# A change to a kernel

A Trainium2 kernel in raw Bass. Each change is traced through the code before it is run; then its result is given, and at the end why.

## The inputs

From the reference program:

~~~python
kernel_name = 'mk_conv_seq_d1_conv_nchw512_r2_243efe'
_drawn_inputs = setup_inputs
def setup_inputs(seed: int=0):
    np.random.seed(seed)
    _w = jnp.asarray
    def _rec_inputs():
        import jax
        import jax.numpy as jnp
        _gk = jax.random.key(seed)
        x = -9.26e-05 + 0.9999 * jax.random.normal(jax.random.fold_in(_gk, 1), (32, 256, 48, 48), jnp.float32)
        return x
    x = _rec_inputs()
    def _L0_conv_setup():
        import jax, jax.numpy as jnp
        import numpy as np
        G = 32
        EPS = 1e-05
        N_ITER = 10
        def isqrt_newton_schulz(A, num_iters):
            B, dim, _ = A.shape
            normA = jnp.linalg.norm(A.reshape(B, -1), axis=1)[:, None, None]
            Y = A / normA
            I = jnp.eye(dim, dtype=A.dtype)[None]
            Z = jnp.broadcast_to(I, A.shape)
            for _ in range(num_iters):
                T = 0.5 * (3.0 * I - Z @ Y)
                Y = Y @ T
                Z = T @ Z
            return Z / jnp.sqrt(normA)
        key = jax.random.key(seed)
        kx, kw, kb = jax.random.split(key, 3)
        x = jax.random.normal(kx, (32, 256, 48, 48), dtype=jnp.float32)
        weight1 = jnp.eye(G, dtype=jnp.float32)[None] + 0.01 * jax.random.normal(kw, (1, G, G), dtype=jnp.float32)
        bias1 = 0.01 * jax.random.normal(kb, (1, G, 1), dtype=jnp.float32)
        return {'x': x, 'weight1': weight1, 'bias1': bias1}
    _L0_conv_all = _L0_conv_setup()
    _L0_conv_in = {k: v for k, v in _L0_conv_all.items() if k in ('weight1', 'bias1')}
    del _L0_conv_all
    return {'x': x, 'L0_conv_weight1': _L0_conv_in['weight1'], 'L0_conv_bias1': _L0_conv_in['bias1']}
def setup_inputs(seed=0):
    import zlib
    import numpy as np
    out = dict(_drawn_inputs(seed))
    spreads = {}
    factors = {'L0_conv_bias1': 5.583}
    for name, (base, spread) in spreads.items():
        noise = np.random.default_rng([zlib.crc32(name.encode()), seed]).standard_normal(out[name].shape)
        drawn = base * np.exp(spread * noise) if base else spread * noise
        out[name] = jnp.asarray(drawn.astype(out[name].dtype))
    for name, factor in factors.items():
        out[name] = (out[name] * factor).astype(out[name].dtype)
    return out
~~~

## The kernel

This version passes the check below. Lines that stand in the diff are not repeated here, as marked.

~~~python
from contextlib import ExitStack
import concourse.bass as bass
from concourse import mybir
FP32 = mybir.dt.float32
FP32R = mybir.dt.float32r
ALU = mybir.AluOpType
ACT = mybir.ActivationFunctionType
AX = mybir.AxisListType
IMAGES, CHANNELS, PIXELS = 32, 256, 48 * 48
G = 32
P = 128
BLOCKS = P // G
HALVES = CHANNELS // P
# ... lines 14 to 36 stand in the diff
    x_v = x.rearrange("n (h p) a b -> n p h (a b)", h=HALVES)
    out_v = out.rearrange("n (h p) a b -> n p h (a b)", h=HALVES)
    ctx = ExitStack()
    with ctx:
        def sb(name, shape, dt=FP32):
            return ctx.enter_context(nc.sbuf_tensor(name, shape, dt))
        def pb(name, shape):
            return ctx.enter_context(nc.psum_tensor(name, shape, FP32))
        def sem(name):
            return ctx.enter_context(nc.semaphore(name))
        xs = [sb(f"image{i}", [P, HALVES, PIXELS]) for i in range(SLOTS)]
        xt = [sb(f"transposed{i}", [P, PIECE]) for i in range(PIECES)]
        parts = [sb(f"parts{i}", [P, 2, PIECE], FP32R) for i in range(IMAGE_PIECES)]
        junk = sb("junk", [P, SHIFT_PIXELS], mybir.dt.bfloat16)
        eye = sb("eye", [P, P])
        eye_col = sb("eye_col", [P, G])
# ... lines 53 to 81 stand in the diff
        y_ps = pb("y_ps", [P, 2, 2 * BANK])
        chain_ps = pb("chain_ps", [P, BANK])
        shift_ps = pb("shift_ps", [P, BANK])
        consts_in = sem("consts_in")
        loaded = [sem(f"loaded{i}") for i in range(SLOTS)]
        stored = [[sem(f"stored{i}_{h}") for h in range(HALVES)] for i in range(SLOTS)]
        eye_ready = sem("eye_ready")
        setup_pool = sem("setup_pool")
        setup_dve = sem("setup_dve")
        consts_ready = sem("consts_ready")
        summed = sem("summed")
        shift_ready = sem("shift_ready")
        shift_copied = sem("shift_copied")
        centred = sem("centred")
        transposed = sem("transposed")
        high_ready = sem("high_ready")
        low_dve = sem("low_dve")
        low_pool = sem("low_pool")
        cov_done = sem("cov_done")
        cov_read = sem("cov_read")
        stats_ready = sem("stats_ready")
        chain_pe = sem("chain_pe")
        chain_dve = sem("chain_dve")
        chain_act = sem("chain_act")
# ... lines 106 to 127 stand in the diff
                sp.dma_start(w_nat[G * b:G * (b + 1), :], weight[0]).then_inc(consts_in, 16)
                sp.dma_start(b_col[G * b:G * (b + 1), :], bias[0]).then_inc(consts_in, 16)
# ... lines 130 to 136 stand in the diff
                        sp.dma_start(xs[n][:, h, :], x_v[bass.ds(SLOTS * r + SLOTS + n, 1), :, h, :].rearrange("o p s -> p (o s)")).then_inc(loaded[n], 16)
        @block.gpsimd
        def _(pool):
            nc.gpsimd.memset(eye[:], 0.0).then_inc(setup_pool, 1)
            pool.wait_ge(setup_pool, 1)
            nc.gpsimd.affine_select(out=eye[:], in_=eye[:], compare_op=ALU.not_equal, fill=1.0, base=0,
                                    pattern=[[-1, P]], channel_multiplier=1).then_inc(eye_ready, 1)
            def low_parts(n):
                for c in range(IMAGE_PIECES):
                    if c % PIECES < POOL_PIECES:
                        pool.wait_ge(high_ready, IMAGE_PIECES * n + c + 1)
                        nc.gpsimd.tensor_tensor(parts[c][:, 1, :], xt[c % PIECES][:], parts[c][:, 0, :].bitcast(FP32),
                                                ALU.subtract).then_inc(low_pool, 1)
            with pool.Fori(0, IMAGES) as n:
# ... lines 151 to 208 stand in the diff
                    act.wait_ge(stored[n][h], 16 * (IMAGES // SLOTS))
        @block.vector
        def _(dve):
            done = [0]
            def then(ins):
                done[0] += 1
                ins.then_inc(setup_dve, 1)
                dve.wait_ge(setup_dve, done[0])
            dve.wait_ge(eye_ready, 1)
            then(nc.vector.memset(blocks[:], 0.0))
            for b in range(BLOCKS):
                rows = slice(G * b, G * (b + 1))
# ... lines 221 to 234 stand in the diff
                     + [low_pool] * POOL_PIECES + [low_dve] * (PIECES - POOL_PIECES))
# ... lines 236 to 274 stand in the diff
                    def link(ins):
                        at[0] += 1
# ... lines 277 to 283 stand in the diff
                                                            op0=ALU.mult, op1=ALU.subtract))
                        link(nc.vector.scalar_tensor_tensor(out=cov[:], in0=neg_cov[:], scalar=-1.0, in1=eps_eye[:],
                                                            op0=ALU.mult, op1=ALU.add))
# ... lines 287 to 293 stand in the diff
                                                            op0=ALU.mult, op1=ALU.add))
# ... lines 295 to 360 stand in the diff
                        nc.tensor.matmul(sums, crossed, mean_col[:], start=False, stop=True)
                        nc.tensor.matmul(chain_ps[rows, C_COV + G:C_COV + G + HALVES], mean_col[:], rests, start=True, stop=True)
                        for h in range(HALVES):
                            ins = nc.tensor.matmul(chain_ps[rows, C_OUTER:C_OUTER + G],
                                                   rests[:, h:h + 1].to_broadcast([P, G]), mean_col[:],
                                                   start=h == 0, stop=h == HALVES - 1)
                    ins.then_inc(chain_pe, 1)
                    return
# ... lines 369 to 442 stand in the diff
    import concourse.bacc as bacc
    from concourse.bass_utils import run_bass_kernel_spmd
    nc = bacc.Bacc("TRN2", target_bir_lowering=False, num_devices=1)
    arrays = {"x": np.ascontiguousarray(x), "weight1": np.ascontiguousarray(L0_conv_weight1),
              "bias1": np.ascontiguousarray(L0_conv_bias1)}
    ins = [nc.dram_tensor(name, a.shape, mybir.dt.from_np(a.dtype), kind="ExternalInput").ap()
           for name, a in arrays.items()]
    out = nc.dram_tensor("y", arrays["x"].shape, FP32, kind="ExternalOutput").ap()
    whiten(nc, *ins, out)
    return run_bass_kernel_spmd(nc, [arrays], core_ids=[0]).results[0]["y"]
~~~

## The check

Each version is built for the chip and then run in the instruction-level simulator with its race detector on. The run must end, and the outputs must be finite and agree with the reference within bounds. A version can fail by a data race, a semaphore race, a deadlock, NaN or inf, wrong values, a read of memory that it has not written, or a refusal by the build. The simulator fills memory that was never written with NaN and refuses most reads of bytes that still belong to an earlier tile.

## Change 1, to the kernel above

~~~diff
--- before.py
+++ after.py
@@ -14,23 +14,25 @@
 SAMPLES = CHANNELS // G * PIXELS
 EPS = 1e-5
 NEWTON = 10
-BATCH = BLOCKS
-BATCHES = IMAGES // BATCH
-SLOTS = 2 * BATCH
+PAIR = 2
+PAIRS = IMAGES // PAIR
+SLOTS = 8
+PERIOD = SLOTS // PAIR
+Q = PAIR * G
 SHIFT_PIXELS = PIXELS // 2
 PIECES = 3
 PIECE = PIXELS // PIECES
 IMAGE_PIECES = HALVES * PIECES
 PIECE_BLOCKS = PIECE // P
 POOL_PIECES = 2
-SHIFT_AT = 3 * PIECE_BLOCKS
+SHIFT_AT = 2
 BANK = 512
 GATHER, NORM, FIRST_NEWTON = 0, 1, 2
 FOLD, SPREAD, OFFSET = FIRST_NEWTON + 2 * NEWTON, FIRST_NEWTON + 2 * NEWTON + 1, FIRST_NEWTON + 2 * NEWTON + 2
 PE_STEPS = OFFSET + 1
 DVE_OPS = [5, 8] + [1, 1] * NEWTON + [5, 2, 1]
 DVE_TOTAL = sum(DVE_OPS)
-C_COV, C_OUTER, C_NORM, C_PRODUCT, C_NEXT, C_SPREAD, C_OFFSET = 0, G + HALVES, 2 * G + HALVES, 0, 2 * P, 0, 2 * P
+C_COV, C_OUTER, C_NORM, C_PRODUCT, C_NEXT, C_SPREAD, C_OFFSET = 0, G + HALVES, 2 * G + HALVES, 0, 2 * Q, 0, 2 * Q
 def dve_after(step):
     return sum(DVE_OPS[:step + 1])
 def whiten(nc, x, weight, bias, out):
@@ -53,29 +55,29 @@
         mean_col = sb("mean_col", [P, G])
         shift_mat = sb("shift_mat", [P, P])
         blocks = sb("blocks", [P, BLOCKS, G])
-        pick = sb("pick", [P, BATCH, BLOCKS, G])
-        eps_eye = sb("eps_eye", [P, G])
-        eye15 = sb("eye15", [P, 2, P])
+        pick = sb("pick", [Q, PAIR, BLOCKS, G])
+        eps_eye = sb("eps_eye", [Q, G])
+        eye15 = sb("eye15", [Q, 2, Q])
         w_nat = sb("w_nat", [P, G])
         w_t = sb("w_t", [P, G])
         b_col = sb("b_col", [P, 1])
         shift_sum = sb("shift_sum", [P, 2])
         shift = sb("shift", [P, 2])
         masked = sb("masked", [P, 2, BLOCKS, G])
-        stats = sb("stats", [P, 2, BATCH, 2 * G + HALVES])
-        gathered = sb("gathered", [P, C_NORM])
-        d_col = sb("d_col", [P, 1])
-        neg_cov = sb("neg_cov", [P, G])
-        cov = sb("cov", [P, G])
-        cov_sq = sb("cov_sq", [P, G])
-        col = sb("col", [P, 12])
-        y_start = sb("y_start", [P, 1, G])
-        yz = sb("yz", [P, 2, P])
-        tu = sb("tu", [P, 2, P])
-        folded = sb("folded", [P, G + 1])
-        apply_w = sb("apply_w", [P, BATCH, BLOCKS, G])
-        d_rep = sb("d_rep", [P, BATCH])
-        y_bias = sb("y_bias", [P, BATCH])
+        stats = sb("stats", [P, 2, PAIR, 2 * G + HALVES])
+        gathered = sb("gathered", [Q, C_NORM])
+        d_col = sb("d_col", [Q, 1])
+        neg_cov = sb("neg_cov", [Q, G])
+        cov = sb("cov", [Q, G])
+        cov_sq = sb("cov_sq", [Q, G])
+        col = sb("col", [Q, 11])
+        y_start = sb("y_start", [Q, 1, G])
+        yz = sb("yz", [Q, 2, Q])
+        tu = sb("tu", [Q, 2, Q])
+        folded = sb("folded", [Q, G + 1])
+        apply_w = sb("apply_w", [P, 2, PAIR, BLOCKS, G])
+        d_rep = sb("d_rep", [P, PAIR])
+        y_bias = sb("y_bias", [P, 2, PAIR])
         credits = sb("credits", [P, 16])
         ROW, N2, ROOT, RECIP, TWICE, HALF_RN, RN, ROOT2, RECIP2, TWICE2, RSQ = (col[:, i:i + 1] for i in range(11))
         cov_ps = pb("cov_ps", [P, 2, BANK])
@@ -106,22 +108,28 @@
         y_done = sem("y_done")
         y_read = sem("y_read")
         block = ctx.enter_context(nc.Block())
-        def phases(eng, phase):
-            phase(0, None, 0, 0, None)
-            with eng.Fori(0, BATCHES // 2 - 1) as r:
-                phase(2 * r + 1, 2 * r, 1, r, r)
-                phase(2 * r + 2, 2 * r + 1, 0, r + 1, r)
-            last = BATCHES // 2 - 1
-            phase(BATCHES - 1, BATCHES - 2, 1, last, last)
-            phase(None, BATCHES - 1, 0, None, last)
+        def exists(r, c):
+            return not isinstance(r, int) or 0 <= c < PAIRS
+        def image(r, c, i):
+            return PAIR * PERIOD * r + PAIR * c + i
+        def slot_of(c, i):
+            return PAIR * (c % PERIOD) + i
+        def later(c, i, d):
+            return c + (i + d) // PAIR, (i + d) % PAIR
         def wait_low(eng, half, o, ahead):
             if o < POOL_PIECES:
                 eng.wait_ge(low_pool, POOL_PIECES * (half + ahead) + o + 1)
             else:
                 eng.wait_ge(low_dve, (PIECES - POOL_PIECES) * (half + ahead) + o - POOL_PIECES + 1)
-        def later(k, i, d):
-            k, i = k + (i + d) // BATCH, (i + d) % BATCH
-            return (k, i) if not isinstance(k, int) or k < BATCHES else None
+        def phases(eng, phase):
+            steady = (PAIRS - 4) // PERIOD
+            for c in range(2):
+                phase(0, c)
+            with eng.Fori(0, steady) as r:
+                for c in range(2, 2 + PERIOD):
+                    phase(r, c)
+            for c in range(2 + PERIOD * steady, PAIRS + 2):
+                phase(0, c)
         @block.sync
         def _(sp):
             for b in range(BLOCKS):
@@ -130,7 +138,7 @@
             for n in range(SLOTS):
                 for h in range(HALVES):
                     sp.dma_start(xs[n][:, h, :], x_v[n, :, h, :]).then_inc(loaded[n], 16)
-            with sp.Fori(0, BATCHES // 2 - 1) as r:
+            with sp.Fori(0, IMAGES // SLOTS - 1) as r:
                 for n in range(SLOTS):
                     for h in range(HALVES):
                         sp.wait_ge(stored[n][h], 16 * r + 16)
@@ -151,58 +159,59 @@
                 low_parts(n)
         @block.scalar
         def _(act):
-            def centre(k, use, parity, i):
-                n = BATCH * k + i
-                slot = xs[BATCH * parity + i]
-                act.wait_ge(loaded[BATCH * parity + i], 32 * use + 32)
-                nc.scalar.activation(junk[:], slot[:, 0, 0:SHIFT_PIXELS], ACT.Identity,
-                                     accum_out=shift_sum[:, i % 2:i % 2 + 1]).then_inc(summed, 1)
-                act.wait_ge(shift_ready, n + 1)
-                nc.scalar.copy(shift[:, i % 2:i % 2 + 1], shift_ps[:, 0:1]).then_inc(shift_copied, 1)
-                act.wait_ge(shift_copied, n + 1 + 1)
+            def sum_shift(r, c, i):
+                n = image(r, c, i)
+                act.wait_ge(loaded[slot_of(c, i)], 32 * (r + c // PERIOD) + 32)
+                nc.scalar.activation(junk[:], xs[slot_of(c, i)][:, 0, 0:SHIFT_PIXELS], ACT.Identity,
+                                     accum_out=shift_sum[:, i:i + 1]).then_inc(summed, 1)
+            def centre(r, c, i, h):
+                n = image(r, c, i)
+                if h == 0:
+                    act.wait_ge(shift_ready, n + 1)
+                    nc.scalar.copy(shift[:, i:i + 1], shift_ps[:, 0:1]).then_inc(shift_copied, 1)
+                    act.wait_ge(shift_copied, n + 1 + 1)
+                slot = xs[slot_of(c, i)]
+                nc.scalar.activation(slot[:, h, :], slot[:, h, :], ACT.Identity, bias=shift[:, i:i + 1],
+                                     accum_out=stats[:, c % 2, i, 2 * G + h:2 * G + h + 1]).then_inc(centred, 1)
+            def output(r, c, i, q):
+                m = IMAGE_PIECES * image(r, c, i) + q
+                h, o = q // PIECES, q % PIECES * PIECE
+                if i == 0 and q == 0:
+                    act.wait_ge(chain_dve, DVE_TOTAL * (PERIOD * r + c) + DVE_TOTAL)
+                act.wait_ge(y_done, m + 1)
+                slot = xs[slot_of(c, i)]
+                nc.scalar.activation(slot[:, h, o:o + PIECE], y_ps[:, q % 2, 0:PIECE], ACT.Identity,
+                                     bias=y_bias[:, c % 2, i:i + 1]).then_inc(y_read, 1)
+                if q % PIECES == PIECES - 1:
+                    act.wait_ge(y_read, m + 1 + 2)
+                    n = image(r, c, i)
+                    dst = out_v[n, :, h, :] if isinstance(n, int) else out_v[bass.ds(n, 1), :, h, :].rearrange("o p s -> p (o s)")
+                    act.dma_start(dst, slot[:, h, :]).then_inc(stored[slot_of(c, i)][h], 16)
+            def roots(r, c):
+                s = PERIOD * r + c
+                act.wait_ge(chain_dve, DVE_TOTAL * s + dve_after(GATHER) + 1)
+                nc.scalar.activation(ROOT, N2, ACT.Sqrt).then_inc(chain_act, 1)
+                act.wait_ge(chain_dve, DVE_TOTAL * s + dve_after(GATHER) + 5)
+                nc.scalar.activation(ROOT2, RN, ACT.Sqrt).then_inc(chain_act, 1)
+            def phase(r, c):
+                for i in range(PAIR):
+                    ahead = later(c, i, 2)
+                    for q in range(IMAGE_PIECES):
+                        if exists(r, c - 2):
+                            output(r, c - 2, i, q)
+                        if q == 0 and i == 0 and exists(r, c - 1):
+                            roots(r, c - 1)
+                        if exists(r, ahead[0]):
+                            if q == 0:
+                                sum_shift(r, *ahead)
+                            elif q == SHIFT_AT:
+                                centre(r, *ahead, 0)
+                            elif q == SHIFT_AT + 2:
+                                centre(r, *ahead, 1)
+            for i in range(PAIR):
+                sum_shift(0, 0, i)
                 for h in range(HALVES):
-                    ins = nc.scalar.activation(slot[:, h, :], slot[:, h, :], ACT.Identity,
-                                               bias=shift[:, i % 2:i % 2 + 1],
-                                               accum_out=stats[:, parity, i, 2 * G + h:2 * G + h + 1])
-                    ins.then_inc(centred, 1)
-            def output(s, parity, i):
-                n = BATCH * s + i
-                slot = xs[BATCH * parity + i]
-                for c in range(IMAGE_PIECES):
-                    h, o = c // PIECES, c % PIECES * PIECE
-                    if i == 0 and c == 0:
-                        act.wait_ge(chain_dve, DVE_TOTAL * s + DVE_TOTAL)
-                    act.wait_ge(y_done, IMAGE_PIECES * n + c + 1)
-                    nc.scalar.activation(slot[:, h, o:o + PIECE], y_ps[:, c % 2, 0:PIECE], ACT.Identity,
-                                         bias=y_bias[:, i:i + 1]).then_inc(y_read, 1)
-                    if c % PIECES == PIECES - 1:
-                        act.wait_ge(y_read, IMAGE_PIECES * n + c + 1 + 2)
-                        act.dma_start(out_at(n, h), slot[:, h, :]).then_inc(stored[BATCH * parity + i][h], 16)
-            def out_at(n, h):
-                if isinstance(n, int):
-                    return out_v[n, :, h, :]
-                return out_v[bass.ds(n, 1), :, h, :].rearrange("o p s -> p (o s)")
-            def phase(k, s, parity, k_use, s_use):
-                if s is not None:
-                    act.wait_ge(chain_dve, DVE_TOTAL * s + dve_after(GATHER) + 1)
-                    nc.scalar.activation(ROOT, N2, ACT.Sqrt).then_inc(chain_act, 1)
-                    act.wait_ge(chain_dve, DVE_TOTAL * s + dve_after(GATHER) + 5)
-                    nc.scalar.activation(ROOT2, RN, ACT.Sqrt).then_inc(chain_act, 1)
-                for i in range(BATCH):
-                    if i >= 2 and s is not None:
-                        output(s, 1 - parity, i - 2)
-                        if i == 3:
-                            output(s, 1 - parity, 2)
-                    following = None if k is None else later(k, i, 2)
-                    if following:
-                        if i < BATCH - 2:
-                            centre(k, k_use, parity, i + 2)
-                        else:
-                            centre(k + 1, k_use + parity, 1 - parity, i + 2 - BATCH)
-                if s is not None:
-                    output(s, 1 - parity, 3)
-            centre(0, 0, 0, 0)
-            centre(0, 0, 0, 1)
+                    centre(0, 0, i, h)
             phases(act, phase)
             for n in range(SLOTS):
                 for h in range(HALVES):
@@ -221,14 +230,14 @@
                 then(nc.vector.memset(blocks[rows, b, :], 1.0))
                 then(nc.vector.tensor_copy(eye_col[rows, :], eye[rows, rows]))
             then(nc.vector.tensor_scalar(mean_col[:], eye_col[:], 1.0 / SAMPLES, None, ALU.mult))
-            then(nc.vector.tensor_scalar(eps_eye[:], eye_col[:], EPS, None, ALU.mult))
+            then(nc.vector.tensor_scalar(eps_eye[:], eye_col[0:Q, :], EPS, None, ALU.mult))
             for b in range(BLOCKS):
                 then(nc.vector.tensor_scalar(shift_mat[:, G * b:G * (b + 1)], eye_col[:],
                                              -1.0 / (BLOCKS * SHIFT_PIXELS), None, ALU.mult))
-                for i in range(BATCH):
-                    then(nc.vector.tensor_copy(pick[:, i, b, :], eye[:, G * i:G * (i + 1)]))
+                for i in range(PAIR):
+                    then(nc.vector.tensor_copy(pick[:, i, b, :], eye[0:Q, G * i:G * (i + 1)]))
             for m in range(2):
-                then(nc.vector.tensor_scalar(eye15[:, m, :], eye[:], 1.5, None, ALU.mult))
+                then(nc.vector.tensor_scalar(eye15[:, m, :], eye[0:Q, 0:Q], 1.5, None, ALU.mult))
             dve.wait_ge(consts_in, 16 * 2 * BLOCKS)
             then(nc.vector.transpose(w_t[:], w_nat[:]))
             ahead = ([shift_copied, stats_ready] + [cov_read, y_read] * 2 + [cov_done] * IMAGE_PIECES
@@ -236,39 +245,39 @@
             for i, free in enumerate(ahead):
                 nc.vector.memset(credits[:, i:i + 1], 0.0).then_inc(free, 1)
             nc.vector.memset(credits[:, len(ahead):len(ahead) + 1], 0.0).then_inc(consts_ready, 1)
-            def transpose(k, parity, i, c):
-                m = IMAGE_PIECES * (BATCH * k + i) + c
-                h, o = c // PIECES, c % PIECES
-                half = HALVES * (BATCH * k + i) + h
+            def transpose(r, c, i, q):
+                h, o = q // PIECES, q % PIECES
+                half = HALVES * image(r, c, i) + h
                 if o == 0:
                     dve.wait_ge(centred, half + 1)
                 wait_low(dve, half, o, 0)
-                nc.vector.transpose(xt[o][:], xs[BATCH * parity + i][:, h, PIECE * o:PIECE * (o + 1)]).then_inc(transposed, 1)
-            def split(k, i, c):
-                m = IMAGE_PIECES * (BATCH * k + i) + c
-                o = c % PIECES
+                nc.vector.transpose(xt[o][:], xs[slot_of(c, i)][:, h, PIECE * o:PIECE * (o + 1)]).then_inc(transposed, 1)
+            def split(r, c, i, q):
+                m = IMAGE_PIECES * image(r, c, i) + q
+                o = q % PIECES
                 dve.wait_ge(transposed, m + 1)
                 dve.wait_ge(cov_done, m + 1)
-                nc.vector.tensor_copy(parts[c][:, 0, :], xt[o][:]).then_inc(high_ready, 1)
+                nc.vector.tensor_copy(parts[q][:, 0, :], xt[o][:]).then_inc(high_ready, 1)
                 if o >= POOL_PIECES:
                     dve.wait_ge(high_ready, m + 1)
-                    nc.vector.tensor_tensor(parts[c][:, 1, :], xt[o][:], parts[c][:, 0, :].bitcast(FP32),
+                    nc.vector.tensor_tensor(parts[q][:, 1, :], xt[o][:], parts[q][:, 0, :].bitcast(FP32),
                                             ALU.subtract).then_inc(low_dve, 1)
-            def covariance_out(k, parity, i):
-                n = BATCH * k + i
+            def covariance_out(r, c, i):
+                n = image(r, c, i)
                 dve.wait_ge(cov_done, IMAGE_PIECES * (n + 1) + IMAGE_PIECES)
                 dve.wait_ge(stats_ready, n + 1)
-                nc.vector.tensor_tensor(masked[:], cov_ps[:, i % 2, 0:2 * P].rearrange("p (m b g) -> p m b g", m=2, b=BLOCKS),
+                nc.vector.tensor_tensor(masked[:], cov_ps[:, i, 0:2 * P].rearrange("p (m b g) -> p m b g", m=2, b=BLOCKS),
                                         blocks[:].unsqueeze(1).to_broadcast([P, 2, BLOCKS, G]), ALU.mult).then_inc(cov_read, 1)
                 dve.wait_ge(cov_read, n + 1 + 2)
-                nc.vector.tensor_reduce(stats[:, parity, i, 0:2 * G].rearrange("p (m g) -> p m g", m=2),
+                nc.vector.tensor_reduce(stats[:, c % 2, i, 0:2 * G].rearrange("p (m g) -> p m g", m=2),
                                         masked[:].rearrange("p m b g -> p m g b"),
                                         AX.X, ALU.add).then_inc(stats_ready, 1)
-            def diagonal(dst, src, n):
+            def diagonal(dst, src, n, rows, count):
                 return nc.vector.tensor_tensor(
-                    dst, src.unsqueeze(2).to_broadcast([P, n, BLOCKS, G]),
-                    blocks[:].unsqueeze(1).to_broadcast([P, n, BLOCKS, G]), ALU.mult)
-            def chain(s, first, last):
+                    dst, src.unsqueeze(2).to_broadcast([rows, n, count, G]),
+                    blocks[0:rows, 0:count, :].unsqueeze(1).to_broadcast([rows, n, count, G]), ALU.mult)
+            def chain(r, c, first, last):
+                s = PERIOD * r + c
                 for t in range(first, last):
                     at = [dve_after(t - 1) if t else 0]
                     dve.wait_ge(chain_pe, PE_STEPS * s + t + 1)
@@ -277,7 +286,7 @@
                         ins.then_inc(chain_dve, 1)
                         dve.wait_ge(chain_dve, DVE_TOTAL * s + at[0])
                     if t == GATHER:
-                        link(nc.vector.tensor_copy(gathered[:], chain_ps[:, 0:C_NORM]))
+                        link(nc.vector.tensor_copy(gathered[:], chain_ps[0:Q, 0:C_NORM]))
                         link(nc.vector.tensor_tensor(d_col[:], gathered[:, G:G + 1], gathered[:, G + 1:G + 2], ALU.add))
                         link(nc.vector.scalar_tensor_tensor(out=neg_cov[:], in0=gathered[:, C_OUTER:C_OUTER + G],
                                                             scalar=d_col[:, 0:1], in1=gathered[:, 0:G],
@@ -287,7 +296,7 @@
                         link(nc.vector.scalar_tensor_tensor(out=cov_sq[:], in0=cov[:], scalar=1.0, in1=cov[:],
                                                             op0=ALU.mult, op1=ALU.mult, accum_out=ROW))
                     elif t == NORM:
-                        link(nc.vector.tensor_copy(N2, chain_ps[:, C_NORM:C_NORM + 1]))
+                        link(nc.vector.tensor_copy(N2, chain_ps[0:Q, C_NORM:C_NORM + 1]))
                         dve.wait_ge(chain_act, 2 * s + 1)
                         link(nc.vector.reciprocal(RECIP, ROOT))
                         link(nc.vector.scalar_tensor_tensor(out=TWICE, in0=N2, scalar=RECIP, in1=ROOT,
@@ -295,66 +304,68 @@
                         link(nc.vector.reciprocal(HALF_RN, TWICE))
                         link(nc.vector.tensor_scalar(RN, HALF_RN, 2.0, None, ALU.mult))
                         link(nc.vector.tensor_scalar(y_start[:, 0, :], cov[:], RN, None, ALU.mult))
-                        link(diagonal(yz[:, 0:1, :].rearrange("p m (b g) -> p m b g", b=BLOCKS), y_start[:], 1))
-                        link(nc.vector.tensor_copy(yz[:, 1, :], eye[:]))
+                        link(diagonal(yz[:, 0:1, :].rearrange("p m (b g) -> p m b g", b=PAIR), y_start[:], 1, Q, PAIR))
+                        link(nc.vector.tensor_copy(yz[:, 1, :], eye[0:Q, 0:Q]))
                     elif t < FOLD and (t - FIRST_NEWTON) % 2 == 0:
                         link(nc.vector.scalar_tensor_tensor(
-                            out=tu[:], in0=chain_ps[:, C_PRODUCT:C_PRODUCT + 2 * P].rearrange("p (m g) -> p m g", m=2),
+                            out=tu[:], in0=chain_ps[0:Q, C_PRODUCT:C_PRODUCT + 2 * Q].rearrange("p (m g) -> p m g", m=2),
                             scalar=-0.5, in1=eye15[:], op0=ALU.mult, op1=ALU.add))
                     elif t < FOLD:
-                        link(nc.vector.tensor_copy(yz[:], chain_ps[:, C_NEXT:C_NEXT + 2 * P].rearrange("p (m g) -> p m g", m=2)))
+                        link(nc.vector.tensor_copy(yz[:], chain_ps[0:Q, C_NEXT:C_NEXT + 2 * Q].rearrange("p (m g) -> p m g", m=2)))
                     elif t == FOLD:
                         dve.wait_ge(chain_act, 2 * s + 2)
                         link(nc.vector.reciprocal(RECIP2, ROOT2))
                         link(nc.vector.scalar_tensor_tensor(out=TWICE2, in0=RN, scalar=RECIP2, in1=ROOT2,
                                                             op0=ALU.mult, op1=ALU.add))
                         link(nc.vector.tensor_scalar(RSQ, TWICE2, 0.5, None, ALU.mult))
-                        link(nc.vector.tensor_scalar(folded[:, 0:G], chain_ps[:, C_PRODUCT:C_PRODUCT + G], RSQ, None, ALU.mult))
+                        link(nc.vector.tensor_scalar(folded[:, 0:G], chain_ps[0:Q, C_PRODUCT:C_PRODUCT + G], RSQ, None, ALU.mult))
                         link(nc.vector.tensor_copy(folded[:, G:G + 1], d_col[:]))
                     elif t == SPREAD:
-                        dve.wait_ge(y_read, BATCH * IMAGE_PIECES * s + 2)
-                        new = chain_ps[:, C_SPREAD:C_SPREAD + BATCH * (G + 1)].rearrange("p (i g) -> p i g", i=BATCH)
-                        link(diagonal(apply_w[:], new[:, :, 0:G], BATCH))
+                        if exists(r, c - 2):
+                            dve.wait_ge(y_read, IMAGE_PIECES * image(r, c - 1, 0) + 2)
+                        new = chain_ps[:, C_SPREAD:C_SPREAD + PAIR * (G + 1)].rearrange("p (i g) -> p i g", i=PAIR)
+                        link(diagonal(apply_w[:, c % 2], new[:, :, 0:G], PAIR, P, BLOCKS))
                         link(nc.vector.tensor_copy(d_rep[:].unsqueeze(2), new[:, :, G:G + 1]))
                     else:
-                        link(nc.vector.tensor_scalar(y_bias[:], chain_ps[:, C_OFFSET:C_OFFSET + BATCH], -1.0,
+                        link(nc.vector.tensor_scalar(y_bias[:, c % 2, :], chain_ps[:, C_OFFSET:C_OFFSET + PAIR], -1.0,
                                                      b_col[:, 0:1], ALU.mult, ALU.add))
-            def phase(k, s, parity, k_use, s_use):
-                for i in range(BATCH):
-                    chained = i < 2 and s is not None
-                    following = None if k is None else later(k, i, 1)
-                    for c in range(IMAGE_PIECES):
-                        step = 2 * (IMAGE_PIECES * i + c)
+            def phase(r, c):
+                for i in range(PAIR):
+                    following = later(c, i, 1)
+                    chained, splits = exists(r, c - 1), exists(r, following[0])
+                    for q in range(IMAGE_PIECES):
+                        step = 2 * (IMAGE_PIECES * i + q)
                         if chained:
-                            chain(s, step, step + 1)
-                        if following:
-                            transpose(following[0], parity if i < BATCH - 1 else 1 - parity, following[1], c)
+                            chain(r, c - 1, step, step + 1)
+                        if splits:
+                            transpose(r, *following, q)
                         if chained:
-                            chain(s, step + 1, step + 2)
-                        if following:
-                            split(following[0], following[1], c)
-                    if k is not None:
-                        covariance_out(k, parity, i)
-                    if i == 1 and s is not None:
-                        chain(s, 4 * IMAGE_PIECES, PE_STEPS)
-            for c in range(IMAGE_PIECES):
-                transpose(0, 0, 0, c)
-                split(0, 0, c)
+                            chain(r, c - 1, step + 1, step + 2)
+                        if splits:
+                            split(r, *following, q)
+                    if exists(r, c):
+                        covariance_out(r, c, i)
+                if chained:
+                    chain(r, c - 1, 2 * PAIR * IMAGE_PIECES, PE_STEPS)
+            for q in range(IMAGE_PIECES):
+                transpose(0, 0, 0, q)
+                split(0, 0, 0, q)
             phases(dve, phase)
         @block.tensor
         def _(pe):
-            def shift_of(k, i):
-                n = BATCH * k + i
+            def shift_of(r, c, i):
+                n = image(r, c, i)
                 pe.wait_ge(summed, n + 1)
                 pe.wait_ge(shift_copied, n + 1)
-                nc.tensor.matmul(shift_ps[:, 0:1], shift_mat[:], shift_sum[:, i % 2:i % 2 + 1],
+                nc.tensor.matmul(shift_ps[:, 0:1], shift_mat[:], shift_sum[:, i:i + 1],
                                  start=True, stop=True).then_inc(shift_ready, 1)
-            def chain(s, parity, t):
+            def chain(r, c, t):
+                s = PERIOD * r + c
                 if t == GATHER:
-                    pe.wait_ge(stats_ready, BATCH * s + BATCH + 1)
-                    for i in range(BATCH):
+                    pe.wait_ge(stats_ready, PAIR * s + PAIR + 1)
+                    for i in range(PAIR):
                         rows = slice(G * i, G * (i + 1))
-                        squares, crossed, rests = (stats[:, parity, i, G * m:min(G * (m + 1), 2 * G + HALVES)] for m in range(3))
+                        squares, crossed, rests = (stats[:, c % 2, i, G * m:min(G * (m + 1), 2 * G + HALVES)] for m in range(3))
                         sums = chain_ps[rows, C_COV:C_COV + G]
                         nc.tensor.matmul(sums, mean_col[:], squares, start=True, stop=False)
                         nc.tensor.matmul(sums, mean_col[:], crossed, start=False, stop=False)
@@ -369,74 +380,68 @@
                 pe.wait_ge(chain_dve, DVE_TOTAL * s + dve_after(t - 1))
                 y_d, z_d = yz[:, 0, :], yz[:, 1, :]
                 if t == NORM:
-                    ins = nc.tensor.matmul(chain_ps[:, C_NORM:C_NORM + 1], blocks[:].rearrange("p b g -> p (b g)"),
+                    ins = nc.tensor.matmul(chain_ps[0:Q, C_NORM:C_NORM + 1], blocks[0:Q, 0:PAIR, :].rearrange("p b g -> p (b g)"),
                                            ROW, start=True, stop=True)
                 elif t < FOLD and (t - FIRST_NEWTON) % 2 == 0:
-                    nc.tensor.matmul(chain_ps[:, C_PRODUCT:C_PRODUCT + P], z_d, y_d, start=True, stop=True)
-                    ins = nc.tensor.matmul(chain_ps[:, C_PRODUCT + P:C_PRODUCT + 2 * P], y_d, z_d, start=True, stop=True)
+                    nc.tensor.matmul(chain_ps[0:Q, C_PRODUCT:C_PRODUCT + Q], z_d, y_d, start=True, stop=True)
+                    ins = nc.tensor.matmul(chain_ps[0:Q, C_PRODUCT + Q:C_PRODUCT + 2 * Q], y_d, z_d, start=True, stop=True)
                 elif t < FOLD:
-                    nc.tensor.matmul(chain_ps[:, C_NEXT:C_NEXT + P], y_d, tu[:, 0, :], start=True, stop=True)
-                    ins = nc.tensor.matmul(chain_ps[:, C_NEXT + P:C_NEXT + 2 * P], z_d, tu[:, 1, :], start=True, stop=True)
+                    nc.tensor.matmul(chain_ps[0:Q, C_NEXT:C_NEXT + Q], y_d, tu[:, 0, :], start=True, stop=True)
+                    ins = nc.tensor.matmul(chain_ps[0:Q, C_NEXT + Q:C_NEXT + 2 * Q], z_d, tu[:, 1, :], start=True, stop=True)
                 elif t == FOLD:
-                    ins = nc.tensor.matmul(chain_ps[:, C_PRODUCT:C_PRODUCT + G], z_d, w_t[:], start=True, stop=True)
+                    ins = nc.tensor.matmul(chain_ps[0:Q, C_PRODUCT:C_PRODUCT + G], z_d, w_t[0:Q, :], start=True, stop=True)
                 elif t == SPREAD:
-                    for i in range(BATCH):
+                    for i in range(PAIR):
                         at = C_SPREAD + (G + 1) * i
                         ins = nc.tensor.matmul(chain_ps[:, at:at + G + 1], pick[:, i, :, :].rearrange("p b g -> p (b g)"),
                                                folded[:], start=True, stop=True)
                 else:
-                    for i in range(BATCH):
+                    for i in range(PAIR):
                         ins = nc.tensor.matmul(chain_ps[:, C_OFFSET + i:C_OFFSET + i + 1],
-                                               apply_w[:, i, :, :].rearrange("p b g -> p (b g)"), d_rep[:, i:i + 1],
+                                               apply_w[:, c % 2, i, :, :].rearrange("p b g -> p (b g)"), d_rep[:, i:i + 1],
                                                start=True, stop=True)
                 ins.then_inc(chain_pe, 1)
-            def covariance(k, i, s, parity, shift_image):
-                if k is not None:
-                    n = BATCH * k + i
+            def covariance(r, c, i, q):
+                n = image(r, c, i)
+                if q == 0:
                     pe.wait_ge(cov_read, n + 1)
-                for b in range(IMAGE_PIECES * PIECE_BLOCKS):
-                    c, o = b // PIECE_BLOCKS, b % PIECE_BLOCKS * P
-                    if k is not None:
-                        if b % PIECE_BLOCKS == 0:
-                            wait_low(pe, HALVES * n + c // PIECES, c % PIECES, 1)
-                        high, low = (parts[c][:, m, o:o + P] for m in range(2))
-                        first, last = b == 0, b == IMAGE_PIECES * PIECE_BLOCKS - 1
-                        nc.tensor.matmul(cov_ps[:, i % 2, 0:2 * P], high, parts[c][:, :, o:o + P], start=first, stop=False)
-                        ins = nc.tensor.matmul(cov_ps[:, i % 2, 0:P], low, low, start=False, stop=last)
-                        if b % PIECE_BLOCKS == PIECE_BLOCKS - 1:
-                            ins.then_inc(cov_done, 1)
-                    if s is not None and i < 2 and b % 3 == 2:
-                        chain(s, 1 - parity, 12 * i + b // 3)
-                    if b == SHIFT_AT and shift_image is not None:
-                        shift_of(*shift_image)
-            def output(s, parity, i):
-                n = BATCH * s + i
-                if i == 0:
-                    pe.wait_ge(chain_dve, DVE_TOTAL * s + DVE_TOTAL)
-                w = apply_w[:, i, :, :].rearrange("p b g -> p (b g)")
-                for c in range(IMAGE_PIECES):
-                    pe.wait_ge(y_read, IMAGE_PIECES * n + c + 1)
-                    h, o = c // PIECES, c % PIECES * PIECE
-                    for a in range(0, PIECE, BANK):
-                        z = min(BANK, PIECE - a)
-                        ins = nc.tensor.matmul(y_ps[:, c % 2, a:a + z], w, xs[BATCH * parity + i][:, h, o + a:o + a + z],
-                                               start=True, stop=True)
-                    ins.then_inc(y_done, 1)
-            def phase(k, s, parity, k_use, s_use):
-                for i in range(BATCH):
-                    if i >= 2 and s is not None:
-                        output(s, 1 - parity, i - 2)
-                        if i == 3:
-                            output(s, 1 - parity, 2)
-                    covariance(k, i, s, parity, None if k is None else later(k, i, 2))
-                    if i == 1 and s is not None:
-                        for t in range(24, PE_STEPS):
-                            chain(s, 1 - parity, t)
-                if s is not None:
-                    output(s, 1 - parity, 3)
+                wait_low(pe, HALVES * n + q // PIECES, q % PIECES, 1)
+                for b in range(PIECE_BLOCKS):
+                    high, low = (parts[q][:, m, P * b:P * (b + 1)] for m in range(2))
+                    first, last = q == 0 and b == 0, q == IMAGE_PIECES - 1 and b == PIECE_BLOCKS - 1
+                    nc.tensor.matmul(cov_ps[:, i, 0:2 * P], high, parts[q][:, :, P * b:P * (b + 1)], start=first, stop=False)
+                    ins = nc.tensor.matmul(cov_ps[:, i, 0:P], low, low, start=False, stop=last)
+                ins.then_inc(cov_done, 1)
+            def output(r, c, i, q):
+                if i == 0 and q == 0:
+                    pe.wait_ge(chain_dve, DVE_TOTAL * (PERIOD * r + c) + DVE_TOTAL)
+                pe.wait_ge(y_read, IMAGE_PIECES * image(r, c, i) + q + 1)
+                h, o = q // PIECES, q % PIECES * PIECE
+                for a in range(0, PIECE, BANK):
+                    z = min(BANK, PIECE - a)
+                    ins = nc.tensor.matmul(y_ps[:, q % 2, a:a + z], apply_w[:, c % 2, i, :, :].rearrange("p b g -> p (b g)"),
+                                           xs[slot_of(c, i)][:, h, o + a:o + a + z], start=True, stop=True)
+                ins.then_inc(y_done, 1)
+            def phase(r, c):
+                for i in range(PAIR):
+                    ahead = later(c, i, 2)
+                    for q in range(IMAGE_PIECES):
+                        step = 2 * (IMAGE_PIECES * i + q)
+                        if exists(r, c):
+                            covariance(r, c, i, q)
+                        if exists(r, c - 1):
+                            chain(r, c - 1, step)
+                        if q == SHIFT_AT and exists(r, ahead[0]):
+                            shift_of(r, *ahead)
+                        if exists(r, c - 2):
+                            output(r, c - 2, i, q)
+                        if exists(r, c - 1):
+                            chain(r, c - 1, step + 1)
+                if exists(r, c - 1):
+                    chain(r, c - 1, PE_STEPS - 1)
             pe.wait_ge(consts_ready, 1)
-            shift_of(0, 0)
-            shift_of(0, 1)
+            for i in range(PAIR):
+                shift_of(0, 0, i)
             phases(pe, phase)
 def kernel(x, L0_conv_weight1, L0_conv_bias1):
     import numpy as np
~~~

### Trace

1. Hunks in order.
- Constants: BATCH 4 becomes PAIR=2, PAIRS=16, SLOTS=8, PERIOD=4, Q=64, SHIFT_AT=2; C_NEXT=C_OFFSET=128.
- SBUF: the chain tiles shrink to 64 partitions; `col` becomes [64,11]; `apply_w` and `y_bias` gain a parity axis.
- Helpers: `exists`, `image`, `slot_of`, `later`, a new `phases`.
- SP: reload loop bound.
- ACT: `centre` splits into `sum_shift` and `centre`; per-piece `output`; `roots`; a new `phase`. Semaphores: summed, shift_ready, shift_copied, centred, y_done, y_read, chain_act, stored.
- DVE setup: `eps_eye`, `pick`, `eye15` on 64 rows.
- DVE transpose, split, covariance_out: re-indexed; `cov_ps[:, i]`.
- DVE chain: rows 0:Q, SPREAD wait, parity writes, new phase.
- PE: shift_of, chain, per-piece covariance and output, new phase.

2. Loop counts. steady=(16-4)//4=3. Phases run 0,1; then r=0..2 with c=2..5, giving pairs 2..13; then 14..17. In the loop `exists` is always true, and the pairs touched run from 0 to 14, all valid. PERIOD is even, so `c % 2` and `c % PERIOD` match the absolute pair. SP bound: 32//8-1=3, equal to the old 8//2-1. The `loaded` wait for pair 14 is 32*3+32=128, four loads of two halves; at r=2, c+1=6 it is 32*(2+1)+32=128 as well.

3. Chain length. PE_STEPS=25, DVE_TOTAL=5+8+20+5+2+1=41. Steps 0..23 are spread over (i,q), and step 24 comes last on both engines. FOLD=22 and SPREAD=23 fall at i=1, q=5.

4. ACT order in phase c: `later(c,i,2)`=(c+1,i). At q=0: output, roots, sum_shift. At q=2: output, centre h=0. At q=4: centre h=1. PE order per q: covariance, chain(step), shift_of at q=2, output, chain(step+1).

5. Does the shift hand-off close a cycle at q=2? ACT `output` q=2 waits for `y_done`. PE reaches it after `shift_of`, which needs `summed>=n+1` (ACT q=0, already issued) and `shift_copied>=n+1` (one credit plus the copy of image n-1, earlier on ACT). `centre` then finds `shift_ready` raised. No cycle here.

6. Does `roots` block? In phase 2, ACT output(0,0,0) needs chain_dve>=41 (end of phase 1) and PE output q=0. PE first runs covariance(2,0,0), whose split came in DVE phase 1, then GATHER of pair 1, which needs `stats_ready>=PAIR*s+PAIR+1`=5: one credit plus four images, met at the end of DVE phase 1. `roots` waits for 41+5+1=47, the N2 copy. That needs PE NORM, issued after output q=0, which waits for `y_read>=m+1`=1, met by the 2 credits. DVE between GATHER and NORM transposes image 5, needing `centred>=11`. Image 5 h=0 was centred in ACT phase 1, i=1. The second wait, 51, is RN, which needs only chain_act and DVE. Both are met.

7. Centring against transposes at i=1. DVE phase c, i=1, transposes (c+1,0), centred in ACT phase c, i=0, q=2 and q=4. Those ACT steps need PE up to output (i=0,q=4), which needs DVE chain steps up to 7 or 8, all within DVE i=0. DVE i=0 transposes (c,1), centred a phase earlier. Every dependency points backward.

8. PE covariance against DVE. covariance(c,1,q) needs the split from DVE i=0. `cov_read>=n+1` with 2 credits needs covariance_out of n-2, done in DVE phase c-1. `split` of image n piece q waits for `cov_done>=m+1` with 6 credits, so it needs covariance of n-1 piece q, which PE issues first at the same (i,q). PE's preceding chain(step-1) needs DVE step-2, issued before that split. covariance_out(c,i) needs 6(n+1) real increments, given at PE (i,5). Counts agree.

9. Reloads. Phase c, i: ACT `sum_shift` of pair c+1 uses the slot of pair c-3, stored in phase c-1. SP walks slots in order: slot n waits for `stored>=16r+16`. The stores come in image order, so SP never waits on a store behind a load that ACT needs.

10. `shift_sum[:, i]` overwrite. The write for image n follows, on ACT, `centre` of n-2, which waited for `shift_ready>=n-1`, so the PE read is complete. In the prologue ACT does sum 0, centre 0, sum 1, and PE's shift_of(1) waits for shift_copied>=2, given by copy 0.

11. Same-engine neighbours on ACT. `junk` is written by each sum_shift with no wait on `summed`. Between two writes ACT waits on shift_ready, which follows PE's wait on `summed`, so the earlier write is complete. `shift[:, i]` is rewritten for n+2, while the centring of n reads it. In between, ACT waits `shift_copied` or `y_read` on its own later instructions. The Trainium skill, "PSUM — Partial Sum Buffer", gives the ScalarE queue as strict FIFO. Independently, shift_of(n+2) follows PE covariance of image n (all pieces, a phase earlier or at i=0), which derives from `centred` through the transposes. For prologue image 0: shift_of(2) at phase 0, q=2 follows only covariance pieces 0..2, so h=1 is not covered through those pieces. There ACT's wait `shift_copied>=3` on copy 1, issued after centre(0,h=1), orders it, and that rests on in-order retirement.

12. `stats[:, c%2]`. ACT writes rests of pair c+1 at phase c, q=2; the same parity was read by PE GATHER of pair c-1 at the start of phase c. `roots(c-1)` at q=0 waited on chain_dve, which follows chain_pe of GATHER, so the read is finished. GATHER's read of rests follows `stats_ready`, downstream of `centred`. DVE's reduce into pair c follows GATHER of c-2, waited on a phase earlier.

13. `apply_w` and `y_bias` parity. SPREAD of pair p (phase p+1) overwrites what outputs of p-2 read in phase p. The wait is `6*image(p-1,0)+2`: two credits plus all outputs before pair p-1. For p=2: 14, i.e. 12 outputs, images 0 and 1. These finished in phase 2, so it neither hangs nor under-waits. It also covers `y_bias`. Output of pair p waits for chain_dve>=41(p+1) on both engines.

14. `chain_ps` bank. GATHER of s+1 has only the stats_ready wait; DVE's step 24 of pair s reads chain_ps[:,128:130] after covariance_out(c,1) raised stats_ready. Is GATHER's write unordered with that read? PE order in phase c+1, q=0: covariance, chain(step 0), then output, whose `chain_dve` wait for pair c-1 comes after GATHER. In phase c: DVE runs covariance_out(c,1), then chain(c-1, 24), which reads the bank. PE: OFFSET of c-1, covariance(c+1,0,0), GATHER of c. The covariance needs cov_read of image (c,0) and a split from DVE (1,0), both earlier than step 24. GATHER needs stats_ready from covariance_out(c,1), also earlier than step 24. The GATHER branch ends in `return` before `pe.wait_ge(chain_dve, ...)`. In the old code PE's `output` waited for `DVE_TOTAL * s + DVE_TOTAL` before the next GATHER; now that wait sits after it.

15. Real numbers. Phase 1: DVE raises stats_ready to 5, then waits for chain_pe>=25 and reads chain_ps[:,128:130]. PE phase 2 writes chain_ps[0:32,0:32] and onward after stats_ready>=5. No semaphore lies between the read and these writes. The columns are disjoint (0..65 against 128..129), but the bank and quadrants 0 and 1 are shared. The Trainium skill, "PSUM — Partial Sum Buffer", says a TensorE write and a VectorE read in one bank and quadrant collide even at disjoint columns.

16. Operands. Matmuls with K=64 start at partition 0, outputs at 0 or 32; all two-input DVE ops start at partition 0. SPREAD spans 66 columns, `pick` gives [64,128]. `col` indices 0..10 fit.

17. Weighing. No deadlock or count error was found. The unordered pair of step 15, DVE's OFFSET read against the next GATHER in one PSUM bank, occurs for every pair from phase 2 on. It ranks above the weaker point in step 11. The forecast is a data race as a PSUM bank conflict; a detector tracking only bytes would let it pass.

Verdict before the run: it fails with a data race (chance of passing: 17 in 100).

### Result

The version failed with a data race.

~~~text
PsumBankConflict: PSUM bank conflict (core 0): PE WRITE(chain_ps) and the earlier DVE READ(chain_ps) both use PSUM bank 6, partitions 0-31, and nothing orders them: the earlier instruction is DVE instruction #161 and engine PE is only synchronized with DVE instructions through #160.
Prior Instruction I-1323 : DVE TensorScalarPtr wait:S[chain_pe]>=25 out=[dt.float32@y_bias_set:[[4, 128], [1, 2]]] in=[dt.float32@chain_ps_set+128:[[512, 128], [1, 2]], -1, dt.float32@b_col_set:[[1, 128], [1, 1]]] op0=AluOpType.mult reverse0=False op1=AluOpType.add reverse1=False apply_transpose=False is_tensor_scalar_addr=False is_scalar_tensor_tensor=False is_tensor_tensor_scan=False negate_second_output=False  update:S[chain_dve]++1
Current Instruction I-3892 :  PE Matmult wait:S[stats_ready]>=R[PE_tmp_3889] out=[dt.float32@chain_ps_set:[[512, 32], [1, 32]]] in=[dt.float32@stats_set+132:[[264, 128], [1, 32]], dt.float32@mean_col_set:[[32, 128], [1, 32]]] start_tensor_calc=True stop_tensor_calc=False tile_size=(128, 32) tile_position=(0, 0) 
~~~

## Trying a fix

Step 15 found it: bank 6 holds `chain_ps`; the prior read is pair 0's OFFSET, waiting for 25, and DVE's #161; PE's GATHER write knows DVE through #160 only. GATHER has to wait for the previous pair's last DVE link, `DVE_TOTAL * s`.

~~~diff
--- before.py
+++ after.py
@@ -364,4 +364,6 @@
                 if t == GATHER:
                     pe.wait_ge(stats_ready, PAIR * s + PAIR + 1)
+                    if exists(r, c - 1):
+                        pe.wait_ge(chain_dve, DVE_TOTAL * s)
                     for i in range(PAIR):
                         rows = slice(G * i, G * (i + 1))
~~~

The wait for 41 * s counts the OFFSET read of pair s - 1, so GATHER of pair s follows it in every phase. That read needs only PE's step 24, issued one phase end earlier, so no cycle closes. Pair 0 has no predecessor and skips the wait. Later increments of `chain_dve` follow GATHER through `chain_pe`. The remaining risk is a fault later than phase 2, which the first stop hid, such as the ScalarE reuse in step 11. Chance of passing: 85 in 100.

The patched version passed the check.

The run confirms that the added wait closes the reported conflict and that no fault it hid stops the check; nothing was run on a chip. It cures the fault and gives up only the overlap of GATHER with the OFFSET read. The forecast's "needs only PE's step 24" is false: DVE also passes SPREAD's `y_read` wait and `covariance_out` first. Its example of a fault later than phase 2 is wrong too: the ScalarE reuse that step 11 leaves open lies in phase 0, ahead of the instruction at which the first run stopped. Running step 24 before `covariance_out(r, c, 1)` is another place, untested.

## Why change 1 failed

The deciding rule stands in the message and in the Trainium skill, "PSUM — Partial Sum Buffer": PSUM is guarded by bank and quadrant, not by address. Before the change DVE ran OFFSET at `i == 1`, ahead of the last two `covariance_out` calls that GATHER's `stats_ready` wait counts, and PE's `output` waited for `DVE_TOTAL * s + DVE_TOTAL` before the next GATHER. On a chip an overlap would raise `PSUM_COLLISION` and could corrupt `y_bias` (not run).

The trace in hindsight. Steps 14 and 15 decided it and hold. One sentence of step 11 is false: `shift_of` for image n+2 does not follow all covariance pieces of image n. PE issues it at `q == SHIFT_AT` in the same (c, i) turn as the covariance of image n, so only pieces 0..2 precede it, for every image and not only image 0. From phase 1 on, the `chain_dve` wait of the chain step just before it covers h=1, because DVE transposed both halves of image n a turn earlier; images 0 and 1 in phase 0 lack that path. The result settles step 17's doubt: the detector tracks banks, not only bytes. Step 11's weaker point, the rewrite of `shift[:, 0]` after the prologue's centre of image 0, is left as it was in the patched version, which passed; that pass settles nothing about the chip.

To carry over. When a pipeline is reordered so that chain steps sharing one PSUM bank move across a phase boundary, check that each round's TensorE writes are ordered after every VectorE or ScalarE access, read or write, to the same bank and quadrant in the previous round, for example by a wait on that access's semaphore. Disjoint columns in the same bank and quadrant do not protect it.
